# A change to a kernel

A Trainium2 kernel in raw Bass. Each change is traced through the code before it is run; then its result is given, and at the end why.

## The inputs

The reference program's inputs, by name, type and shape:

~~~text
x: float32 [1250, 512]
src: int32 [40000]
dst: int32 [40000]
edge_attr_128: float32 [40000, 128]
edge_weight: float32 [40000]
L0_gnn_wc: float32 [512, 512]
L0_gnn_wn: float32 [512, 512]
L0_gnn_bias: float32 [512]
L1_gnn_Wq: float32 [2, 512, 512]
L1_gnn_bq: float32 [2, 512]
L1_gnn_Wk: float32 [2, 512, 512]
L1_gnn_Wv: float32 [2, 512, 512]
L1_gnn_Wo: float32 [2, 512, 512]
L1_gnn_bo: float32 [2, 512]
L1_gnn_W1: float32 [2, 256, 512]
L1_gnn_b1: float32 [2, 256]
L1_gnn_W2: float32 [2, 512, 256]
L1_gnn_b2: float32 [2, 512]
L1_gnn_g1: float32 [2, 512]
L1_gnn_beta1: float32 [2, 512]
L1_gnn_g2: float32 [2, 512]
L1_gnn_beta2: float32 [2, 512]
L1_gnn_ln_g: float32 [512]
L1_gnn_ln_b: float32 [512]
L2_gnn_W: float32 [512, 512]
L2_gnn_b: float32 [512]
L3_gnn_W_edge: float32 [128, 512]
L3_gnn_b_edge: float32 [512]
L3_gnn_eps: float32 []
L3_gnn_W1: float32 [512, 1024]
L3_gnn_b1: float32 [1024]
L3_gnn_g1: float32 [1024]
L3_gnn_be1: float32 [1024]
L3_gnn_W2: float32 [1024, 512]
L3_gnn_b2: float32 [512]
L3_gnn_g2: float32 [512]
L3_gnn_be2: float32 [512]
L3_gnn_gA: float32 [512]
L3_gnn_bA: float32 [512]
L3_gnn_M1: float32 [512, 1024]
L3_gnn_M2: float32 [1024, 512]
L3_gnn_gB: float32 [512]
L3_gnn_bB: float32 [512]
~~~

## The kernel

This version passes the check below. Parts that the changes do not touch are left out, as marked.

~~~python
import concourse.bass as bass
from concourse import mybir
F32 = mybir.dt.float32
F32R = mybir.dt.float32r
F16 = mybir.dt.float16
BF16 = mybir.dt.bfloat16
I32 = mybir.dt.int32
U32 = mybir.dt.uint32
U16 = mybir.dt.uint16
ALU = mybir.AluOpType
ACT = mybir.ActivationFunctionType
AX = mybir.AxisListType.X
P = 128
N = 1250
D = 512
E = 40000
NB = -(-N // P)
NP = NB * P
KC = D // P
EC = 320
EP = E // EC
assert EP * EC == E and EP <= P
GT = 4
GE = GT * P
REC = 4
# ... lines 26 to 28 left out
NK3 = 3 * NB
NG = -(-((E + NK3 * (P - 1)) // P + NB * (GT - 1)) // (2 * GT)) * 2
NG3 = -(-(E // GE + NK3) // 2) * 2
NT, NT3 = NG * GT, NG3 * GT
TC = 4
TP = NT3 // TC
assert TP * TC == NT3 and TP <= P and NT <= 512
# ... lines 36 to 47 left out
class Steps:
    def __init__(self, nc, eng, sem):
        self.sem, self.eng, self.n = nc.alloc_semaphore(sem) if isinstance(sem, str) else sem, eng, 0
    def mark(self, ins):
        ins.then_inc(self.sem, 1)
        self.n += 1
        return self.n
    def then(self, ins):
        self.eng.wait_ge(self.sem, self.mark(ins))
class Region:
    def __init__(self, nc, start, end):
        self.nc, self.at, self.end = nc, start, end
    def take(self, name, shape, dt):
        size = {F32: 4, F32R: 4, I32: 4, U32: 4, F16: 2, BF16: 2, U16: 2}[dt]
        for n in shape[1:]:
            size *= n
        t = self.nc.alloc_sbuf_tensor_at(name, shape, dt, offset=self.at)
        self.at += -(-size // 32) * 32
        assert self.at <= self.end, (name, self.at, self.end)
        return t
class Norm:
# ... lines 69 to 74 left out
    def stats(self, dve, me, b, *rows):
        for j, piece in enumerate(rows):
            me.mark(dve.bn_stats(self.pieces[:, b, j, :], piece))
        dve.wait_ge(me.sem, me.n)
        me.mark(dve.bn_aggr(self.mean_var[:, b, :], self.pieces[:, b, 0:len(rows), :]))
    def variance(self, dve, me, ready, first=0, end=None):
        dve.wait_ge(me.sem, me.n)
        dve.tensor_scalar(self.var[:, first:end], self.mean_var[:, first:end, 1], EPS, None, ALU.add).then_inc(ready, 1)
    def invert(self, dve, me, first=0, end=None):
# ... lines 84 to 89 left out
def gate(eng, sem, value, passed):
    eng.wait_ge(sem, value)
    eng.sem_inc(passed, 1)
# ... lines 93 to 96 left out
def constants(nc, k):
    made = nc.alloc_semaphore("const_made")
    with nc.Block() as block:
        @block.gpsimd
        def _(pool):
# ... lines 102 to 109 left out
            pool.iota(k.node_row[:], pattern=[[1, NP]], base=0, channel_multiplier=0,
                      allow_small_or_imprecise_dtypes=True).then_inc(made, 1)
            pool.iota(k.row128[:], pattern=[[1, P]], base=1, channel_multiplier=0,
                      allow_small_or_imprecise_dtypes=True).then_inc(made, 1)
            pool.iota(k.row128f[:], pattern=[[1, P]], base=1, channel_multiplier=0,
                      allow_small_or_imprecise_dtypes=True).then_inc(made, 1)
            pool.iota(k.groups_row[:], pattern=[[1, NG3]], base=0, channel_multiplier=0,
                      allow_small_or_imprecise_dtypes=True).then_inc(made, 1)
            pool.iota(k.pad_rows[:], pattern=[[0, 1]], base=0, channel_multiplier=1,
                      allow_small_or_imprecise_dtypes=True).then_inc(made, 1)
            pool.iota(k.tile_of[:], pattern=[[TP, TC]], base=0, channel_multiplier=1,
                      allow_small_or_imprecise_dtypes=True).then_inc(made, 1)
            pool.wait_ge(made, 11)
            pool.tensor_copy(k.ident16[:], k.ident[:]).then_inc(made, 1)
            pool.tensor_scalar(k.pad_rows[:], k.pad_rows[:], float(last_rows(NB - 1)), 1.0, ALU.is_ge, ALU.mult).then_inc(made, 1)
            pool.wait_ge(made, 13)
MOVED = (0, 1, 3)
PARTS_OF = (lambda k, high, low, c: k.rec[0:EP, c, 0:1], lambda k, high, low, c: k.rec[0:EP, c, 1:2], lambda k, high, low, c: k.rec[0:EP, c, 3:4],
            lambda k, high, low, c: high[0:EP, c:c + 1].bitcast(F32), lambda k, high, low, c: low[0:EP, c:c + 1].bitcast(F32))
# ... lines 129 to 150 stand in the diff
    src_written, id_made = S("src_written"), S("id_made")
    rows_hot, cols_hot, cols_weighted, tile_placed, placed = S("rows_hot"), S("cols_hot"), S("cols_weighted"), S("tile_placed"), S("pe_part_placed")
    high_copied, merged, acc_cleared = S("pe_high_copied"), S("slots_merged"), S("acc_cleared")
    slots_turned, slots_copied, moves_made, tiles_moved = S("slots_turned"), S("slots_copied"), S("tile_moves_made"), S("tiles_moved")
    r = Region(nc, k.beta_end, k.acc_end)
    prefix_at = r.at
    prefix = r.take("prefix", [P, NK3, EC], F32)
    is_in_at = r.at
    is_in = r.take("is_in", [P, NK3, EC], BF16)
    xt = r.take("xt_in", [P, KC, NP], F32)
    wc = r.take("wc", [P, KC, D], F32)
    wn = r.take("wn", [P, KC, D], F32)
    bias, product = r.take("bias0", [P, D], F32), r.take("alpha_product", [P, 2, D], F32)
    r = Region(nc, prefix_at, is_in_at)
# ... lines 165 to 175 stand in the diff
    col_hot = rings.take("col_hot", [P, SHOTS, P], BF16)
    col_part = rings.take("col_part", [P, SHOTS, PARTS, P], F32R)
    r = Region(nc, k.acc_end, rings.at)
    turned_slots, dst_i3 = r.take("turned_slots", [TP, 3, TC, P], F32R), r.take("slot3_dst_i", [P, 2, NT3], I32)
    r = Region(nc, rings.at, ARENA_END)
    slots = r.take("slots3", [P, NT3, REC], F32)
    ew_s, bidx_f = r.take("ew_s", [P, EC], F32), r.take("bidx_f", [P, EC], F32)
    one_row = r.take("one_row", [P, EC], BF16)
    small, small_i = r.take("small", [P, 6, NK3], F32), r.take("small_i", [P, 2, NK3], I32)
    first_tile, tile_end, shift1 = (r.take(n, [P, NK3], F32) for n in ("first_tile", "tile_end", "shift1"))
    in_tiles, in_block, groups_b, tiles_i = (r.take("in_tiles", [P, NK3], F32), r.take("in_block", [P, NB], F32), r.take("groups_b", [P, 2, NB], F32),
                                             r.take("tiles_i", [P, 2, NK3], I32))
    chosen, new_tile = r.take("chosen", [P, TC, NK3], F32), r.take("new_tile", [P, TC], F32)
    slot_wb, pe_w = r.take("slot_wb", [P, NT3], BF16), r.take("pe_w", [P, NT3], F32)
    key_f, key_i = r.take("key_f", [P, 3, NG3], F32), r.take("key_i", [P, 2, NG3], I32)
    id_col, id_col_i = r.take("id_col", [P, 2], F32), r.take("id_col_i", [P, 3], I32)
    moves = r.take("tile_moves", [TP, TC, NT], F32R)
    ps_off, ps_tot, ps_d, ps_p = k.bank[:, 4, :], k.bank[:, 5, :], k.bank, k.bank[:, 3:3 + PARTS, 0:NT3]
    DENSE = 3
    with nc.Block() as block:
        T, OFF, TOT, GRP, GS, M = range(6)
        @block.sync
        def _(sp):
            sp.wait_ge(cleared, 4)
            sp.dma_start(dst_i[0:EP, :], a.dst.rearrange("(p c) -> p c", c=EC)).then_inc(loaded, 16)
            sp.dma_start(src_i[0:EP, :], a.src.rearrange("(p c) -> p c", c=EC)).then_inc(loaded, 16)
            sp.dma_start(ew_s[0:EP, :], a.edge_weight.rearrange("(p c) -> p c", c=EC)).then_inc(loaded, 16)
            whole = (N // P) * P
            sp.dma_start(k.alpha[:, 0:N // P, :], a.x[0:whole, :].rearrange("(b p) f -> p b f", p=P)).then_inc(x_loaded, 16)
# ... lines 205 to 219 stand in the diff
                      allow_small_or_imprecise_dtypes=True).then_inc(id_made, 1)
            pool.wait_ge(id_made, 1)
            pool.wait_ge(columns_made, 1)
            pool.tensor_scalar(k.rec[:, :, 3], k.rec[:, :, 3], id_col[:, 1:2], None, ALU.add).then_inc(id_made, 1)
            pool.wait_ge(w_high_made, 1)
            pool.tensor_tensor(ew_low[:], ew_s[:], ew_high[:].bitcast(F32), ALU.subtract).then_inc(w_low_made, 1)
            pool.wait_ge(bias_loaded, 16)
            for b in range(NB):
                pool.wait_ge(dense_copied, b + 1)
# ... lines 229 to 257 stand in the diff
                dve.wait_ge(offsets_ready, 2)
                me.mark(dve.tensor_copy(row(OFF), ps_off[:, 0:NK3]))
                me.mark(dve.tensor_scalar(in_tiles[:], ps_tot[:, 0:NK3], float(P - 1), None, ALU.add))
                me.then(dve.tensor_scalar(row(TOT), ps_tot[:, 0:NK3], float(GE - 1), None, ALU.add))
                me.then(dve.tensor_copy(small_i[:, 0, :], row(TOT)))
                me.then(dve.tensor_scalar(small_i[:, 1, :], small_i[:, 0, :], GE.bit_length() - 1, None, ALU.arith_shift_right))
                me.then(dve.tensor_copy(row(GRP), small_i[:, 1, :]))
                me.then(dve.tensor_tensor_scan(row(GS), k.ones[:, 0:NK3], row(GRP), 0.0, ALU.mult, ALU.add))
                me.then(dve.tensor_tensor(row(GS), row(GS), row(GRP), ALU.subtract))
                me.then(dve.tensor_scalar(row(M), row(GS), float(GE), -1.0, ALU.mult, ALU.add))
                me.then(dve.tensor_tensor(row(M), row(M), row(OFF), ALU.add))
                me.then(dve.tensor_tensor(counts, counts, row(M).unsqueeze(2).to_broadcast([P, NK3, EC]), ALU.add))
                me.then(dve.tensor_tensor(counts, counts, is_in[:], ALU.mult))
                me.then(dve.tensor_reduce(lin[:, 0, :], counts.rearrange("p b c -> p c b"), axis=AX, op=ALU.add))
                me.then(dve.tensor_copy(lin_i[:, 0, :], lin[:, 0, :]))
                me.mark(dve.tensor_scalar(lin_i[:, 1, :], lin_i[:, 0, :], P - 1, None, ALU.bitwise_and))
# ... lines 274 to 289 stand in the diff
            me.then(dve.tensor_scalar(id_col_i[:, 2:3], id_col_i[:, 0:1], 7, None, ALU.bitwise_and))
            me.then(dve.tensor_copy(id_col[:], id_col_i[:, 1:3]))
            me.mark(dve.tensor_scalar(id_col[:, 0:1], id_col[:, 0:1], 256.0, 1.0, ALU.mult, ALU.add))
            me.then(dve.tensor_scalar(id_col[:, 1:2], id_col[:, 1:2], 512.0, None, ALU.mult))
            dve.sem_inc(columns_made, 1)
            dve.wait_ge(loaded, 48)
            me.mark(dve.tensor_scalar(bidx[:], dst_i[:], 7, None, ALU.arith_shift_right))
            me.mark(dve.tensor_scalar(dloc[:], dst_i[:], P - 1, None, ALU.bitwise_and))
            me.mark(dve.tensor_copy(k.rec[:, :, 0], src_i[:]))
            me.then(dve.tensor_copy(k.rec[:, :, 2], ew_s[:]))
            me.mark(dve.tensor_scalar(k.rec[:, :, 1], dloc[:], id_col[:, 0:1], None, ALU.add))
            me.mark(dve.tensor_copy(bidx_f[:], bidx[:]))
# ... lines 302 to 311 stand in the diff
                dve.tensor_scalar(col_hot[0:EP, u, :], k.row128[0:EP, :], slot_row[0:EP, c:c + 1], None, ALU.is_equal).then_inc(cols_hot, 1)
                if c >= SHOTS:
                    dve.wait_ge(tile_placed, c - SHOTS + 1)
                for q, part in BY_DVE[c % 2]:
                    dve.tensor_scalar(col_part[0:EP, u, q, :], k.row128[0:EP, :], slot_row[0:EP, c:c + 1], part(k, ew_high, ew_low, c), ALU.is_equal, ALU.mult)
                dve.tensor_scalar(row_hot[0:EP, u, :], k.node_row[0:EP, 0:NT3], slot_tile[0:EP, c:c + 1], None, ALU.is_equal).then_inc(rows_hot, 1)
            key, div, col = key_f[:, 0, :], key_f[:, 1, :], key_f[:, 2, :]
            me.then(dve.tensor_scalar(key, k.groups_row[:], small[:, GS, 1:2], None, ALU.is_ge))
            for b in range(2, NK3):
                me.then(dve.scalar_tensor_tensor(key, k.groups_row[:], small[:, GS, b:b + 1], key, ALU.is_ge, ALU.add))
            me.then(dve.tensor_scalar(div, key, 171.0, None, ALU.mult))
            me.then(dve.tensor_copy(key_i[:, 0, :], div))
            me.then(dve.tensor_scalar(key_i[:, 1, :], key_i[:, 0, :], 9, None, ALU.arith_shift_right))
            me.then(dve.tensor_copy(div, key_i[:, 1, :]))
            me.then(dve.scalar_tensor_tensor(col, div, -3.0, key, ALU.mult, ALU.add))
            me.then(dve.tensor_scalar(col, col, float(C3), None, ALU.mult))
            me.then(dve.scalar_tensor_tensor(key, div, float(NP), col, ALU.mult, ALU.add))
            me.then(dve.tensor_copy(k.place3[:], key[0:1, :]))
# ... lines 330 to 333 left out
            me.then(dve.tensor_reduce(in_block[:], of_block, axis=AX, op=ALU.add))
            me.then(dve.tensor_scalar(in_block[:], in_block[:], float(GT - 1), None, ALU.add))
# ... lines 336 to 341 left out
            me.then(dve.tensor_scalar(k.blk_f[:], k.groups_row[0:1, 0:NG], first_group[0:1, 1:2], None, ALU.is_ge))
            for b in range(2, NB):
                me.then(dve.scalar_tensor_tensor(k.blk_f[:], k.groups_row[0:1, 0:NG], first_group[0:1, b:b + 1], k.blk_f[:], ALU.is_ge, ALU.add))
            me.then(dve.tensor_copy(k.blk[:], k.blk_f[:]))
            me.then(dve.tensor_scalar(first_tile[:], small[:, GS, :], float(GT), None, ALU.mult))
            me.then(dve.tensor_tensor(tile_end[:], first_tile[:], in_tiles[:], ALU.add))
            shift_b = shift1[:].rearrange("p (b t) -> p b t", t=3)
            me.then(dve.tensor_scalar(shift_b[:, :, 0], first_group, float(GT), 1.0, ALU.mult, ALU.add))
            for t in range(1, 3):
                me.then(dve.tensor_tensor(shift_b[:, :, t], shift_b[:, :, t - 1], of_block[:, :, t - 1], ALU.add))
            me.then(dve.tensor_tensor(shift1[:], shift1[:], first_tile[:], ALU.subtract))
            for c in range(TC):
                t = k.tile_of[:, c:c + 1]
                me.then(dve.tensor_scalar(chosen[:, c, :], first_tile[:], t, None, ALU.is_le))
                me.then(dve.scalar_tensor_tensor(chosen[:, c, :], tile_end[:], t, chosen[:, c, :], ALU.is_gt, ALU.mult))
                me.then(dve.scalar_tensor_tensor(chosen[:, c, :], shift1[:], t, chosen[:, c, :], ALU.add, ALU.mult))
            me.then(dve.tensor_reduce(new_tile[:], chosen[:], axis=AX, op=ALU.add))
            for c in range(TC):
                dve.tensor_scalar(moves[:, c, :], k.node_row[0:TP, 1:NT + 1], new_tile[0:TP, c:c + 1], None, ALU.is_equal).then_inc(moves_made, 1)
# ... lines 361 to 370 stand in the diff
            me.mark(dve.tensor_scalar(dst_i3[:, 1, :], dst_i3[:, 0, :], 255, None, ALU.bitwise_and))
            me.then(dve.tensor_copy(k.slot_w[:, 0, :], slot_wb[:]))
            me.mark(dve.tensor_copy(k.slot3_dst[:], dst_i3[:, 1, :]))
            me.then(dve.tensor_tensor(k.slot_w[:, 1, :], pe_w[:], k.slot_w[:, 0, :], ALU.subtract))
            me.mark(dve.tensor_tensor(k.slot3_src[:].rearrange("p (g j) -> p g j", j=GT), slots[:, :, 0].rearrange("p (g j) -> p g j", j=GT),
                                      col.unsqueeze(2).to_broadcast([P, NG3, GT]), ALU.subtract))
            me.then(dve.tensor_copy(slot_wb[:], k.slot_w[:, 1, :]))
            me.then(dve.tensor_copy(k.slot_w[:, 3, :], slot_wb[:]))
            me.then(dve.tensor_tensor(k.slot_w[:, 2, :], k.slot_w[:, 1, :], k.slot_w[:, 3, :], ALU.subtract))
            me.then(dve.tensor_copy(k.slot_w[:, 1, :], k.slot_w[:, 3, :]))
        @block.tensor
        def _(pe):
            pe.wait_ge(x_loaded, 32)
            for b in range(NB):
                if b >= DENSE:
                    pe.wait_ge(xt_copied, b - DENSE + 1)
                for c in range(KC):
                    t = pe.transpose(ps_d[:, b % DENSE, c * P:(c + 1) * P], k.alpha[:, b, c * P:(c + 1) * P], k.ident[:])
                t.then_inc(x_transposed, 1)
            pe.wait_ge(wc_loaded, 16)
            pe.wait_ge(xt_copied, NB)
            for n in range(2 * NB):
                b, w = n % NB, (wc, wn)[n // NB]
                if n == NB // 2:
                    pe.wait_ge(totals_ready, 1)
                    pe.matmul(ps_off[:, 0:NK3], k.before[:], small[:, T, :], start=True, stop=True).then_inc(offsets_ready, 1)
                    pe.matmul(ps_tot[:, 0:NK3], k.ones[:, 0:P], small[:, T, :], start=True, stop=True).then_inc(offsets_ready, 1)
                if n == NB:
                    pe.wait_ge(wn_loaded, 16)
                if n >= DENSE:
                    pe.wait_ge(dense_copied, n - DENSE + 1)
                for c in range(KC):
# ... lines 403 to 417 stand in the diff
                if q == 0:
                    pe.wait_ge(dense_copied, 2 * NB)
                for c in range(TC):
                    t = pe.transpose(ps_d[0:TP, q, c * P:(c + 1) * P], slots[:, c * TP:(c + 1) * TP, part], k.ident[:])
                t.then_inc(slots_turned, 1)
            pe.wait_ge(moves_made, TC)
            for q in range(len(MOVED)):
                pe.wait_ge(slots_copied, q + 1)
                for c in range(TC):
                    m = pe.matmul(ps_p[:, q, 0:NT], turned_slots[:, q, c, :], moves[:, c, :], start=(c == 0), stop=(c == TC - 1))
                m.then_inc(tiles_moved, 1)
        @block.scalar
        def _(act):
            for b in range(NB):
                act.wait_ge(x_transposed, b + 1)
                act.copy(xt[:, :, b * P:(b + 1) * P], ps_d[:, b % DENSE, :].rearrange("p (c n) -> p c n", c=KC)).then_inc(xt_copied, 1)
            act.wait_ge(loaded, 48)
            act.copy(ew_high[:], ew_s[:]).then_inc(w_high_made, 1)
            for n in range(2 * NB):
                act.wait_ge(dense_done, n + 1)
                if 2 <= n < NB:
                    act.wait_ge(alpha_added, 2 * (n - 2) + 1)
# ... lines 440 to 446 stand in the diff
                    act.wait_ge(tile_placed, c - SHOTS + 1)
                for q, part in BY_ACT[c % 2]:
                    last = act.activation(col_part[0:EP, u, q, :], col_hot[0:EP, u, :], ACT.Copy, scale=part(k, ew_high, ew_low, c))
                last.then_inc(cols_weighted, 1)
            act.wait_ge(placed, 1)
            act.copy(pe_w[:], ps_p[:, 3, :]).then_inc(high_copied, 1)
            acc_c = k.acc_c[:].rearrange("p b n -> p (b n)").rearrange("p (i n) -> p i n", n=512)
            for i in range(ACC_BY_ACT):
                act.activation(acc_c[:, i, :], k.node_row[:, 0:512], ACT.Copy, scale=0.0)
            for q in range(len(MOVED)):
                act.wait_ge(slots_turned, q + 1)
                act.copy(turned_slots[:, q, :, :], ps_d[0:TP, q, :].rearrange("p (c n) -> p c n", c=TC)).then_inc(slots_copied, 1)
            for q, to in enumerate((k.src_idx, k.slot_dst, k.id_idx)):
                act.wait_ge(tiles_moved, q + 1)
                act.copy(to[:], ps_p[:, q, 0:NT])
def edge_matrices(nc, k):
    S = nc.alloc_semaphore
    hots_built, chunk_done, added = S("hots_built"), S("chunk_done"), S("chunk_added")
    weighted = S("hots_weighted")
    r = Region(nc, k.acc_end, ARENA_END)
# ... lines 467 to 469 left out
    with nc.Block() as block:
        @block.vector
        def _(dve):
            def build(g, u):
                for j in range(GT):
                    t = g * GT + j
                    dve.tensor_scalar(hot_dst[:, u, j, 0, :], k.row128[:], k.slot3_dst[:, bass.ds(t, 1)], None, ALU.is_equal).then_inc(hots_built, 1)
                for j in range(GT):
                    t = g * GT + j
                    if j < 2:
                        dve.tensor_scalar(hot_dst[:, u, j, 1, :], k.row128[:], k.slot3_dst[:, bass.ds(t, 1)], k.slot_w[:, 0, bass.ds(t, 1)],
                                          ALU.is_equal, ALU.mult)
                    last = dve.tensor_scalar(hot_src[:, u, j, 0:C3], k.node_row[:, 0:C3], k.slot3_src[:, bass.ds(t, 1)], None, ALU.is_equal)
                last.then_inc(hots_built, 1)
            def add(g, u):
                to = dve.value_load(k.place3[0:1, bass.ds(g, 1)], min_val=0, max_val=(NB - 1) * NP + 2 * C3)
                dve.wait_ge(added, g * 2 + 4)
                for c, acc in enumerate((acc_c, acc_a)):
                    dve.wait_ge(chunk_done, g * 2 + c + 5)
                    rows = acc[:, bass.ds(to, C3)]
                    dve.tensor_tensor(rows, k.bank[:, 2 * u + c, 0:C3], rows, ALU.add).then_inc(added, 1)
            dve.sem_inc(added, 4)
# ... lines 492 to 500 left out
        def _(act):
            with act.Fori(0, NG3 // 2) as i:
                for u in range(2):
                    g = i * 2 + u
                    act.wait_ge(chunk_done, g * 2 + 2)
                    for j in range(GT):
                        act.wait_ge(hots_built, g * (GT + 1) + j + 1)
                        for q in (1, 2) if j < 2 else (0, 1, 2):
                            last = act.activation(hot_dst[:, u, j, 1 + q, :], hot_dst[:, u, j, 0, :], ACT.Copy,
                                                  scale=k.slot_w[:, q, bass.ds(g * GT + j, 1)])
                    last.then_inc(weighted, 1)
        @block.tensor
        def _(pe):
            pe.sem_inc(chunk_done, 4)
            with pe.Fori(0, NG3 // 2) as i:
                for u in range(2):
                    g = i * 2 + u
                    pe.wait_ge(hots_built, g * (GT + 1) + GT + 1)
                    for c, parts in enumerate(((0,), (1, 2, 3))):
# ... lines 520 to 527 left out
def transpose_weights_of_edges(nc, k):
    S = nc.alloc_semaphore
    ROWS = 3
    transposed, copied, stored, summed = S("at_transposed"), S("at_copied"), [S(f"at_stored{u}") for u in range(ROWS)], S("deg_summed")
    r = Region(nc, k.acc_end, ARENA_END)
    rows = r.take("at_rows", [P, ROWS, NP], F32)
    with nc.Block() as block:
# ... lines 535 to 559 left out
        def _(dve):
            dve.tensor_reduce(k.deg[:], k.acc_a[:], axis=AX, op=ALU.add).then_inc(summed, 1)
            dve.wait_ge(summed, 1)
def layer0(nc, k):
    S = nc.alloc_semaphore
# ... lines 565 to 567 left out
    r = Region(nc, k.acc_end - 4 * NB * NP, k.tail - 4 * KC * NP)
# ... lines 569 to 572 left out
    with nc.Block() as block:
# ... lines 574 to 607 left out
        def _(dve):
# ... lines 609 to 611 left out
            for q, (part, op, n) in enumerate(((dst_part, ALU.bitwise_and, 255), (dst_part, ALU.arith_shift_right, 8),
                                               (id_part, ALU.arith_shift_right, 9), (id_part, ALU.bitwise_and, 511))):
                me.mark(dve.tensor_scalar(bits[:, q, :], part[:], n, None, op))
            dve.wait_ge(me.sem, me.n)
            me.mark(dve.tensor_copy(k.slot_dst[:], bits[:, 0, :]))
            me.then(dve.tensor_copy(number[:], bits[:, 1:4, :]))
            me.then(dve.scalar_tensor_tensor(number[:, 1, :], number[:, 0, :], 8.0, number[:, 1, :], ALU.mult, ALU.add))
            me.then(dve.scalar_tensor_tensor(number[:, 2, :], number[:, 1, :], float(EC), number[:, 2, :], ALU.mult, ALU.add))
            me.then(dve.tensor_copy(k.id_idx[:], number[:, 2, :]))
            for s in range(NB):
                dve.wait_ge(ct_copied, s + 1)
                me.mark(dve.tensor_reduce(k.counts[:, s:s + 1], k.ct[:, s, :], axis=AX, op=ALU.add))
            dve.wait_ge(me.sem, me.n)
            me.mark(dve.tensor_copy(inv[:, 0:NB - 1], k.counts[:, 0:NB - 1]))
            me.then(dve.tensor_tensor(inv[:, NB - 1:NB], k.counts[:, NB - 1:NB], k.pad_rows[:], ALU.add))
            me.then(dve.reciprocal(inv[:], inv[:]))
            for s in range(NB):
# ... lines 629 to 632 left out
                me.mark(dve.tensor_scalar(k.mask[:, s, :], k.acc_c[:, s, :], 0.5, NEVER, ALU.is_lt, ALU.mult))
# ... lines 634 to 644 left out
def exact(pe, to, left, right, chunks, arrive=None):
    for n, c in enumerate(chunks):
        if arrive:
            arrive(c)
        pe.matmul(to, left(0, c), right(0, c), start=(n == 0), stop=False)
        pe.matmul(to, left(0, c), right(1, c), start=False, stop=False)
        m = pe.matmul(to, left(1, c), right(0, c), start=False, stop=(n == len(chunks) - 1))
# ... lines 652 to 658 left out
def project(nc, k, a, l, at):
    S = at.sem
# ... lines 661 to 667 left out
    r = Region(nc, at.temps, k.tail - 4 * KC * NP)
# ... lines 669 to 672 left out
    x_high = Region(nc, at.agg_start, at.temps).take("px_high", [P, KC, NP], F32R)
    r = Region(nc, at.val_start, at.temps)
# ... lines 675 to 678 left out
    with nc.Block() as block:
        @block.sync
        def _(sp):
            def load(j):
                sp.dma_start(rows[j][:], weights[j][bass.ds(l, 1), :, :].rearrange("l (o p) i -> p (l o) i", p=P)).then_inc(w_loaded[j], 16)
# ... lines 684 to 686 left out
            for v, n in ((a.L1_gnn_bq, KC), (a.L1_gnn_bo, KC), (a.L1_gnn_g1, KC), (a.L1_gnn_beta1, KC), (a.L1_gnn_b1, FF // P),
                         (a.L1_gnn_b2, KC), (a.L1_gnn_g2, KC), (a.L1_gnn_beta2, KC)):
                sp.dma_start(at.vec_rows[row:row + n, :], v[bass.ds(l, 1), :].rearrange("l (c p) -> (l c) p", p=P)).then_inc(v_loaded, 16)
# ... lines 690 to 793 left out
FRING = 2
# ... lines 795 to 807 left out
def gather_edge_features(nc, pool, r, k, a, l):
    S = nc.alloc_semaphore
# ... lines 810 to 813 left out
    ids = r.take("ids", [P, share * GT], U32)
    rows = r.take("feature_rows", [P, FRING, GT * ED], F32)
    parts = r.take("feature_parts", [P, 2, 2, GT * ED], F32R)
    def gather(g):
        for j in range(GT):
            pool.indirect_dma_start(out=rows[:, g % FRING, j * ED:(j + 1) * ED], out_offset=None, in_=a.edge_attr_128,
                                    in_offset=bass.IndirectOffsetOnAxis(ap=ids[:, g * GT + j:g * GT + j + 1], axis=0)).then_inc(got[g % FRING], 16)
    def split(g):
# ... lines 822 to 829 left out
        pool.dma_start(k.features_dram[bass.ds(l, 1), g * P:(g + 1) * P, :].rearrange("l p n -> (l p) n"),
                       parts[:, u, :, :].rearrange("p q n -> p (q n)").bitcast(F32)).then_inc(saved[u], 16)
    pool.tensor_copy(ids[:], k.id_idx[:, bass.ds(l * (share * GT), share * GT)]).then_inc(staged, 1)
# ... lines 833 to 841 left out
def attend(nc, k, a, l, at):
    S = at.sem
    loaded, ones_set = [[S(f"tile{u}{j}_loaded") for j in range(6)] for u in range(2)], S("key_ones_set")
# ... lines 845 to 848 left out
    r = Region(nc, at.temps, k.tail - 4 * KC * NP)
# ... lines 850 to 864 left out
    with nc.Block() as block:
# ... lines 866 to 869 left out
        def _(sp):
            for h in range(H):
# ... lines 872 to 875 left out
                for j, (to, kind) in enumerate(((keys[0:DH, u, :], 2), (keys[DH:P, u, :], 3),
                                                (queries[0:DH, u, :], 0), (queries[DH:P, u, :], 0),
                                                (keys_more[0:DH, u, :], 2), (queries_more[0:DH, u, :], 1))):
                    sp.dma_start(to.bitcast(F32), k.qk_dram[kind, p, rows, :]).then_inc(loaded[u][j], 16)
        @block.tensor
        def _(pe):
# ... lines 882 to 889 left out
            def maximum(h, b):
                u = h % 2
                if b == 0:
                    for j in range(6):
                        pe.wait_ge(loaded[u][j], 16 * (h // 2 + 1))
# ... lines 895 to 899 left out
                for at0, wide in CHUNKS:
                    to = k.bank[:, next_bank("max"), 0:wide]
                    pe.matmul(to, queries[:, u, b * P:(b + 1) * P], keys[:, u, at0:at0 + wide], start=True, stop=False)
                    pe.matmul(to, queries_more[:, u, b * P:(b + 1) * P], keys_more[:, u, at0:at0 + wide], start=False, stop=True).then_inc(scored, 1)
            def turn(h):
                pe.wait_ge(max_ready, h + 1)
                for i in range(2):
                    to = k.bank[0:3, next_bank("turn"), :].bitcast(BF16)
                    for b in range(5):
                        t = pe.transpose(to[:, b * P:(b + 1) * P], parts[:, 5 * i + b, :], k.ident16[:])
                    t.then_inc(max_turned, 1)
            def scores(h, j):
# ... lines 912 to 914 left out
                for at0, wide in CHUNKS:
                    to = k.bank[:, next_bank("exp"), 0:wide]
                    pe.matmul(to, keys[:, u, j * P:(j + 1) * P], queries[:, u, at0:at0 + wide], start=True, stop=False)
                    pe.matmul(to, keys_more[:, u, j * P:(j + 1) * P], queries_more[:, u, at0:at0 + wide], start=False, stop=True).then_inc(st_done, 1)
# ... lines 919 to 940 left out
        def _(act):
# ... lines 942 to 949 left out
            for n in range(H * NB):
                if n >= NPT:
                    act.wait_ge(pv_done, n - NPT + 1)
                for c, (at0, wide) in enumerate(CHUNKS):
# ... lines 954 to 962 left out
        def _(dve):
# ... lines 964 to 967 left out
            def maximum(h, b):
                for c, (at0, wide) in enumerate(CHUNKS):
# ... lines 970 to 976 left out
            def negate(h):
                dve.wait_ge(maxed, 3 * NB * (h + 1))
                me.then(dve.tensor_reduce(m0[:], maxes[:], axis=AX, op=ALU.max))
# ... lines 980 to 992 left out
            def finish(p, c):
# ... lines 994 to 997 left out
                over, to = inv[:, 0:at1 - at0], at.agg[:, p, at0:at1]
                me.then(dve.tensor_scalar(over, sums[:, at0:at1], 1e-16, None, ALU.add))
                me.then(dve.reciprocal(over, over))
                dve.tensor_tensor(to, to, over, ALU.mult).then_inc(pair_done, 1)
# ... lines 1002 to 1021 left out
def finish_layer(nc, k, a, l, at):
    S = at.sem
# ... lines 1024 to 1026 left out
    r = Region(nc, at.val_start, k.tail - 4 * KC * NP)
    rows = [r.take(f"wo12_rows{j}", [P, n, m], F32) for j, (n, m) in enumerate(((KC, D), (FF // P, D), (KC, FF)))]
# ... lines 1029 to 1036 left out
    with nc.Block() as block:
        @block.sync
        def _(sp):
            for j, (w, n, m) in enumerate(((a.L1_gnn_Wo, KC, D), (a.L1_gnn_W1, FP, D), (a.L1_gnn_W2, KC, FF))):
                sp.dma_start(rows[j][:], w[bass.ds(l, 1), :, :].rearrange("l (o p) i -> p (l o) i", p=P)).then_inc(w_loaded[j], 16)
        @block.tensor
        def _(pe):
            for n, (j, c, o, to) in enumerate(turns):
# ... lines 1045 to 1065 left out
        def _(act):
            for n, (j, c, o, to) in enumerate(turns):
                act.wait_ge(w_turned, n + 1)
                act.copy(to, k.bank[:, n % 2, 0:o * P]).then_inc(w_copied, 1)
# ... lines 1070 to 1101 left out
def layer1(nc, k, a):
# ... lines 1103 to 1109 left out
    r = Region(nc, k.shared_end, k.tail - 4 * KC * NP)
# ... lines 1111 to 1127 left out
def layer2(nc, k, a):
    S = nc.alloc_semaphore
# ... lines 1130 to 1138 left out
    r = Region(nc, k.x3_end, k.tail - 4 * KC * NP)
# ... lines 1140 to 1143 left out
    part = r.take("l2_part", [P, 2, D], F32)
# ... lines 1145 to 1150 left out
    r = Region(nc, k.tail, ARENA_END)
    raw, weights = r.take("at_raw", [P, TILES, NB, P], F32), r.take("at", [P, TILES, 2, NB, P], F32R)
    h_high = r.take("h_high", [P, NB, D], F32R)
    with nc.Block() as block:
        @block.sync
        def _(sp):
            sp.dma_start(x[:], k.x1_dram.rearrange("(b p) f -> p b f", p=P)).then_inc(x1_loaded, 16)
            for j, (row, v) in enumerate(((shift, a.L1_gnn_ln_b), (gain, a.L1_gnn_ln_g), (bias, a.L2_gnn_b), (b_edge, a.L3_gnn_b_edge))):
# ... lines 1159 to 1214 left out
        def _(act):
# ... lines 1216 to 1227 left out
            for n, (first, end) in enumerate(BATCHES):
# ... lines 1229 to 1244 left out
            for n, (first, end) in enumerate(last_batches):
# ... lines 1246 to 1249 left out
        def _(dve):
# ... lines 1251 to 1264 left out
            for n, (first, end) in enumerate(BATCHES):
# ... lines 1266 to 1282 left out
            for n, (first, end) in enumerate(last_batches):
                for b in range(first, end):
# ... lines 1285 to 1288 left out
                    dve.tensor_tensor(part[:, b % 2, :], k.bank[:, 6 + b % 2, :], h[:, b, :], ALU.add).then_inc(y_done, 1)
                    dve.wait_ge(y_done, b + 1)
                    dve.wait_ge(x2b_ready, b + 1)
                    me.then(dve.scalar_tensor_tensor(x[:, b, :], part[:, b % 2, :], dinv[:, b:b + 1], x[:, b, :], ALU.mult, ALU.add))
# ... lines 1293 to 1298 left out
WHOLE = (0,)
XRING = 4
SPLIT = [j for j in range(GT) if j not in WHOLE]
def edge_messages(nc, k, a):
    S = nc.alloc_semaphore
# ... lines 1304 to 1307 left out
    r = Region(nc, k.agg_end, ARENA_END)
# ... lines 1309 to 1320 left out
    with nc.Block() as block:
        @block.sync
        def _(sp):
            def load(i, u):
                sp.dma_start(ea[:, u].rearrange("p q j n -> p (q j n)").bitcast(F32),
                             features[bass.ds((i * 2 + u) * P, P), :]).then_inc(got_e[u], 16)
# ... lines 1327 to 1334 left out
        def _(pool):
            for g in range(NG):
                for j in range(GT):
# ... lines 1338 to 1340 left out
                    pool.indirect_dma_start(out=xg[:, g % XRING, j, :], out_offset=None, in_=k.table_dram,
                                            in_offset=bass.IndirectOffsetOnAxis(ap=k.src_idx[:, t:t + 1], axis=0)).then_inc(got_x[g % XRING], 16)
        @block.tensor
        def _(pe):
# ... lines 1345 to 1350 left out
            def embed(i, u):
                g = i * 2 + u
                pe.wait_ge(e_copied, g * 2 + 2)
                for j in range(GT):
                    pe.wait_ge(added_x, g * GT + GT + j + 1)
                    to, at = k.bank[:, 2 + j, :], slice(j * P, (j + 1) * P)
                    pe.matmul(to, et[:, u, 0, at], w_high[:], start=True, stop=False)
                    pe.matmul(to, et[:, u, 0, at], w_low[:], start=False, stop=False)
                    pe.matmul(to, et[:, u, 1, at], w_high[:], start=False, stop=True).then_inc(emb_done, 1)
# ... lines 1360 to 1387 left out
        def _(act):
# ... lines 1389 to 1395 left out
            def relu(i, u, first=False):
# ... lines 1397 to 1399 left out
                for j in range(GT):
                    act.wait_ge(added_x, g * GT + 2 * GT + j + 1)
                    to = whole[:, u, WHOLE.index(j), :] if j in WHOLE else high[:, u, SPLIT.index(j), :]
                    act.activation(to, msg[:, j, :], ACT.Relu).then_inc(relu_done, 1)
# ... lines 1404 to 1417 left out
        def _(dve):
# ... lines 1419 to 1442 left out
            def add_sum(g):
                to = dve.value_load(k.blk[0:1, g:g + 1], min_val=0, max_val=NB - 1) * D
                dve.wait_ge(summed, g + 1)
                dve.wait_ge(agg_added, g + 2)
                rows = agg[:, bass.ds(to, D)]
                dve.tensor_tensor(rows, k.bank[:, 6 + g % 2, :], rows, ALU.add).then_inc(agg_added, 1)
            dve.sem_inc(added_x, 2 * GT)
# ... lines 1450 to 1464 left out
def widen(nc, k, a):
    S = nc.alloc_semaphore
# ... lines 1467 to 1472 left out
    r = Region(nc, k.wide_end, ARENA_END)
# ... lines 1474 to 1479 left out
    raw = Region(nc, k.wide_end, ARENA_END).take("w31_raw", [P, KC, D2], F32)
    gelu = Region(nc, k.x3_end, k.agg_end).take("gelu31", [P, 2, 512], F32)
    h = k.agg
    plan = [("product", b) for b in range(NB)]
    for n, (_, end) in enumerate(BATCHES):
# ... lines 1485 to 1488 left out
    with nc.Block() as block:
        @block.sync
        def _(sp):
            sp.dma_start(one_eps[:], row_of(a.L3_gnn_eps)).then_inc(eps_loaded, 16)
            for j, v in enumerate((a.L3_gnn_g1, a.L3_gnn_be1)):
# ... lines 1494 to 1537 left out
        def _(act):
# ... lines 1539 to 1544 left out
            for n, (batch, c) in enumerate(turns):
# ... lines 1546 to 1603 left out
def narrow(nc, k, a, second, out):
    S, which = nc.alloc_semaphore, "ab"[second]
# ... lines 1606 to 1609 left out
    r = Region(nc, k.wide_end, ARENA_END)
# ... lines 1611 to 1619 left out
    raw = Region(nc, k.wide_end, ARENA_END).take("w32_raw" + which, [P, 2 * KC, D], F32)
# ... lines 1621 to 1624 left out
    with nc.Block() as block:
# ... lines 1626 to 1657 left out
        def _(act):
# ... lines 1659 to 1661 left out
            for step, (j, n) in enumerate(steps):
# ... lines 1663 to 1670 left out
        def _(dve):
# ... lines 1672 to 1708 left out
            for step, (j, n) in enumerate(steps):
                (first_norm, second_norm)[j](*batches[n], step)
            dve.wait_ge(result, NB)
def widen_again(nc, k, a):
    S = nc.alloc_semaphore
    w_loaded, w_high, w_low = [S(f"m1_loaded{c}") for c in range(KC)], S("m1_high"), S("m1_low")
    h_turned, h_high, h_low, done, gelu_high, gelu_low = S("ha_turned"), S("ha_high"), S("ha_low"), S("m_done"), S("m_gelu_high"), S("m_gelu_low")
    r = Region(nc, k.wide_end, ARENA_END)
# ... lines 1717 to 1720 left out
    raw = Region(nc, raw_at, ARENA_END).take("m1_raw", [P, KC, D2], F32)
    pieces = [(batch, o) for batch in range(len(BATCHES)) for o in range(2 * KC)]
    with nc.Block() as block:
# ... lines 1724 to 1728 left out
        def _(pe):
# ... lines 1730 to 1739 left out
            for n, (batch, o) in enumerate(pieces):
# ... lines 1741 to 1750 left out
        def _(act):
# ... lines 1752 to 1762 left out
            for n, (batch, o) in enumerate(pieces):
# ... lines 1764 to 1771 left out
        def _(dve):
            def low_part(b):
                dve.wait_ge(h_high, b + 1)
                dve.tensor_tensor(ht[:, b, 1, :, :], k.bank[:, b % 2, :].rearrange("p (c n) -> p c n", c=KC), ht[:, b, 0, :, :].bitcast(F32),
                                  ALU.subtract).then_inc(h_low, 1)
            for b in range(NB - 4):
                low_part(b)
            for c in range(KC):
                dve.wait_ge(w_high, c + 1)
                dve.tensor_tensor(w[:, 1, c, :], raw[:, c, :], w[:, 0, c, :].bitcast(F32), ALU.subtract).then_inc(w_low, 1)
            for b in range(NB - 4, NB):
                low_part(b)
            for n, (batch, o) in enumerate(pieces):
                first, end = BATCHES[batch]
                dve.wait_ge(gelu_high, n + 1)
                dve.tensor_tensor(k.wide_t[:, first:end, 1, o, :], gelu[:, n % 2, 0:(end - first) * P].rearrange("p (b n) -> p b n", n=P),
                                  k.wide_t[:, first:end, 0, o, :].bitcast(F32), ALU.subtract).then_inc(gelu_low, 1)
            dve.wait_ge(gelu_low, len(pieces))
class Names:
# ... lines 1791 to 1797 stand in the diff
    k.features_dram = nc.dram_tensor("features_dram", (LAYERS, NG // LAYERS * P, 2 * GT * ED), F32).ap()
    k.x1_dram = nc.dram_tensor("x1_dram", (NP, D), F32).ap()
    k.bank = nc.alloc_psum_tensor("bank", [P, 8, 512], F32)
    r = Region(nc, ARENA, ARENA_END)
    k.ident = r.take("ident", [P, P], F32)
    k.row128f = r.take("row128f", [P, P], F32)
    k.blk = r.take("blk", [1, NG], I32)
    k.slot_dst = r.take("slot_dst", [P, NT], F32)
    k.src_idx = r.take("src_idx", [P, NT], U32)
    k.deg = r.take("deg", [P, NB], F32)
    k.late_start = r.at
    k.before = r.take("before", [P, P], F32)
    k.ones = r.take("ones", [P, P], F32)
    k.node_row = r.take("node_row", [P, NP], F16)
    k.row128 = r.take("row128", [P, P], F16)
    k.groups_row = r.take("groups_row", [P, NG3], F32)
    k.id_idx = r.take("id_idx", [P, NT], U32)
    k.ident16 = r.take("ident16", [P, P], BF16)
# ... lines 1816 to 1821 left out
    k.rec = r.take("rec", [P, EC, REC], F32)
    k.slot3_src, k.slot3_dst = r.take("slot3_src", [P, NT3], F32), r.take("slot3_dst", [P, NT3], F32)
    k.slot_w_at = r.at
    k.slot_w = r.take("slot_w", [P, 4, NT3], F32)
# ... lines 1826 to 1832 left out
    r = Region(nc, k.tail, ARENA_END)
# ... lines 1834 to 1845 left out
    r = Region(nc, k.late_start, ARENA_END)
# ... lines 1847 to 1865 left out
def kernel(**inputs):
# ... lines 1867 to 1871 left out
    for name in _INS:
# ... lines 1873 to 1875 left out
        a.__dict__[name] = nc.dram_tensor(f"in_{name}", array.shape, mybir.dt.from_np(array.dtype), kind="ExternalInput").ap()
    out = nc.dram_tensor("out_0", (N, D), F32, kind="ExternalOutput").ap()
    program(nc, a, out)
    return run_bass_kernel_spmd(nc, [arrays], core_ids=[0]).results[0]["out_0"]
~~~

## The check

Each version is built for the chip and then run in the instruction-level simulator with its race detector on. The run must end, and the outputs must be finite and agree with the reference within bounds. A version can fail by a data race, a semaphore race, a deadlock, NaN or inf, wrong values, a read of memory that it has not written, or a refusal by the build. The simulator fills memory that was never written with NaN and refuses most reads of bytes that still belong to an earlier tile.

## Change 1, to the kernel above

~~~diff
--- before.py
+++ after.py
@@ -129,22 +129,12 @@
 BY_DVE = ((list(enumerate(PARTS_OF))[0:1]), (list(enumerate(PARTS_OF))[0:2]))
 BY_ACT = ((list(enumerate(PARTS_OF))[1:]), (list(enumerate(PARTS_OF))[2:]))
 ACC_BY_ACT = NB * NP // 512
-PE_COLS = 184
 PARTS = 5
 SHOTS = 3
-def scatter_edges(pool, first, edge_pos, rec, slots_dram, slots, scattered):
-    for n, c in enumerate(range(first, EC)):
-        i, u = n // 16, n // 8 % 2
-        if n % 8 == 0 and i:
-            pool.wait_ge(scattered[u], 128 * i)
-        pool.indirect_dma_start(
-            out=slots_dram, out_offset=bass.IndirectOffsetOnAxis(ap=edge_pos[:, c:c + 1], axis=0),
-            in_=rec[:, c, :], in_offset=None, bounds_check=slots - 1, oob_is_err=False).then_inc(scattered[u], 16)
 def sort_edges(nc, k, a):
     S = nc.alloc_semaphore
-    cleared, loaded, prefilled = S("edges_cleared"), S("edges_loaded"), S("slots_prefilled")
-    pads_made, totals_ready, offsets_ready, pos_ready = S("pads_made"), S("totals_ready"), S("offsets_ready"), S("pos_ready")
-    scattered, read_back = [S(f"scattered3{u}") for u in range(2)], S("read_back3")
+    cleared, loaded = S("edges_cleared"), S("edges_loaded")
+    totals_ready, offsets_ready, pos_ready = S("totals_ready"), S("offsets_ready"), S("pos_ready")
     x_loaded, wc_loaded, wn_loaded, x_transposed, xt_copied = S("x_loaded"), S("wc_loaded"), S("wn_loaded"), S("x_transposed"), S("xt_copied")
     dense_done, dense_copied, alpha_added, bias_loaded = S("dense0_done"), S("dense0_copied"), S("alpha_added"), S("bias0_loaded")
     columns_made, w_high_made, w_low_made = S("id_columns_made"), S("ew_high_made"), S("ew_low_made")
@@ -165,11 +155,10 @@
     src_i, dst_i = r.take("src_i", [P, EC], I32), r.take("dst_i", [P, EC], I32)
     bidx, dloc, third = r.take("bidx", [P, EC], I32), r.take("dloc", [P, EC], I32), r.take("third", [P, EC], F32)
     bucket3 = r.take("bucket3", [P, EC], F32)
-    pads = Region(nc, is_in_at - 4 * NT3 * REC, is_in_at).take("pads", [P, NT3, REC], F32)
     r = Region(nc, is_in_at, k.acc_end)
     lin_i, lin = r.take("lin_i", [P, 3, EC], I32), r.take("lin", [P, 3, EC], F32)
     r = Region(nc, k.slot_w_at, k.slot_w_end)
-    slot_row, slot_tile, pos3 = r.take("slot_row", [P, EC], F32), r.take("slot_tile", [P, EC], F32), r.take("pos3", [P, EC], U32)
+    slot_row, slot_tile = r.take("slot_row", [P, EC], F32), r.take("slot_tile", [P, EC], F32)
     ew_high, ew_low = r.take("ew_high", [P, EC], F32R), r.take("ew_low", [P, EC], F32R)
     rings = Region(nc, k.acc_end, ARENA_END)
     row_hot = rings.take("row_hot", [P, SHOTS, NT3], F32R)
@@ -205,15 +194,7 @@
             sp.dma_start(k.alpha[0:N - whole, N // P, :], a.x[whole:N, :]).then_inc(x_loaded, 16)
             sp.dma_start(wc[:], a.L0_gnn_wc.rearrange("(c p) n -> p c n", p=P)).then_inc(wc_loaded, 16)
             sp.dma_start(wn[:], a.L0_gnn_wn.rearrange("(c p) n -> p c n", p=P)).then_inc(wn_loaded, 16)
-            sp.wait_ge(pads_made, 1)
-            sp.dma_start(k.slots3_dram.rearrange("(p t) w -> p (t w)", p=P),
-                         pads[:].rearrange("p t w -> p (t w)")).then_inc(prefilled, 16)
             sp.dma_start(bias[:], row_of(a.L0_gnn_bias)).then_inc(bias_loaded, 16)
-            for u in range(2):
-                sp.wait_ge(scattered[u], 16 * len([n for n in range(EC - PE_COLS) if n // 8 % 2 == u]))
-            sp.dma_start(slots[:].rearrange("p t w -> p (t w)"),
-                         k.slots3_dram.rearrange("(p t) w -> p (t w)", p=P)).then_inc(read_back, 16)
-            sp.wait_ge(read_back, 16)
         @block.gpsimd
         def _(pool):
             pool.iota(k.rec[:, :, 3], pattern=[[1, EC]], base=0, channel_multiplier=0,
@@ -229,29 +210,21 @@
                 pool.tensor_tensor(k.alpha[:, b, :], k.alpha[:, b, :], product[:, b % 2, :], ALU.add).then_inc(alpha_added, 1)
                 pool.wait_ge(alpha_added, 2 * b + 1)
                 pool.tensor_tensor(k.alpha[:, b, :], k.alpha[:, b, :], bias[:], ALU.add).then_inc(alpha_added, 1)
-            pool.wait_ge(id_made, 2)
-            pool.wait_ge(pos_ready, 1)
-            pool.wait_ge(prefilled, 16)
-            scatter_edges(pool, PE_COLS, pos3, k.rec, k.slots3_dram, P * NT3, scattered)
             pool.wait_ge(dense_copied, 2 * NB)
             pool.wait_ge(xt_copied, NB)
             pool.wait_ge(alpha_added, 2 * NB)
             pool.memset(k.acc_a[:].rearrange("p b n -> p (b n)"), 0.0).then_inc(acc_cleared, 1)
-            for u in range(2):
-                pool.wait_ge(scattered[u], 16 * len([n for n in range(EC - PE_COLS) if n // 8 % 2 == u]))
         @block.vector
         def _(dve):
             me = Steps(nc, dve, "sort_dve")
             def row(j):
                 return small[:, j, :]
-            def place(bucket, to):
+            def place(bucket):
                 for b in range(NK3):
                     me.mark(dve.tensor_scalar(is_in[:, b, :], bucket[:], float(b), None, ALU.is_equal))
                 dve.wait_ge(me.sem, me.n)
                 counts = prefix[:]
                 for b in range(NK3):
-                    if b == NK3 * 3 // 4:
-                        dve.wait_ge(prefilled, 16)
                     me.mark(dve.tensor_tensor_scan(counts[:, b, :], one_row[:], is_in[:, b, :], 0.0, ALU.mult, ALU.add))
                 dve.wait_ge(me.sem, me.n)
                 dve.tensor_copy(row(T), counts[:, :, EC - 1]).then_inc(totals_ready, 1)
@@ -274,16 +247,12 @@
                 me.then(dve.tensor_scalar(lin_i[:, 2, :], lin_i[:, 0, :], 7, None, ALU.arith_shift_right))
                 me.mark(dve.tensor_copy(lin[:, 1, :], lin_i[:, 1, :]))
                 me.then(dve.tensor_copy(slot_tile[:], lin_i[:, 2, :]))
-                me.mark(dve.scalar_tensor_tensor(lin[:, 2, :], lin[:, 1, :], float(NT3), slot_tile[:], ALU.mult, ALU.add))
-                me.then(dve.tensor_scalar(lin[:, 0, :], bidx_f[:], float(NB), float(16 * P * NT3), ALU.is_ge, ALU.mult))
-                me.then(dve.tensor_tensor(lin[:, 2, :], lin[:, 2, :], lin[:, 0, :], ALU.add))
-                dve.tensor_copy(to[:], lin[:, 2, :]).then_inc(pos_ready, 1)
+                dve.sem_inc(pos_ready, 1)
                 me.then(dve.tensor_scalar(slot_row[:], lin[:, 1, :], 1.0, None, ALU.add))
             dve.memset(dst_i[:], NP).then_inc(cleared, 1)
             dve.memset(src_i[:], 0).then_inc(cleared, 1)
             dve.memset(ew_s[:], 0.0).then_inc(cleared, 1)
             dve.memset(k.alpha[:, NB - 1, :], 0.0).then_inc(cleared, 1)
-            dve.memset(pads[:], 0.0).then_inc(pads_made, 1)
             me.mark(dve.memset(one_row[:], 1.0))
             me.then(dve.tensor_copy(id_col_i[:, 0:1], k.tile_of[:, 0:1]))
             me.mark(dve.tensor_scalar(id_col_i[:, 1:2], id_col_i[:, 0:1], 3, None, ALU.arith_shift_right))
@@ -302,10 +271,10 @@
             me.then(dve.tensor_scalar(third[:], k.rec[:, :, 0], float(C3), None, ALU.is_ge))
             me.then(dve.scalar_tensor_tensor(third[:], k.rec[:, :, 0], float(2 * C3), third[:], ALU.is_ge, ALU.add))
             me.then(dve.scalar_tensor_tensor(bucket3[:], bidx_f[:], 3.0, third[:], ALU.mult, ALU.add))
-            place(bucket3, pos3)
+            place(bucket3)
             dve.wait_ge(id_made, 2)
             dve.wait_ge(w_low_made, 1)
-            for c in range(PE_COLS):
+            for c in range(EC):
                 u = c % SHOTS
                 if c >= SHOTS:
                     dve.wait_ge(cols_weighted, c - SHOTS + 1)
@@ -361,10 +330,8 @@
             dve.wait_ge(placed, 1)
             dve.wait_ge(high_copied, 1)
             me.then(dve.tensor_tensor(pe_w[:], ps_p[:, 4, :], pe_w[:], ALU.add))
-            dve.wait_ge(read_back, 16)
             for q, part in enumerate(MOVED):
-                dve.tensor_tensor(slots[:, :, part], ps_p[:, q, :], slots[:, :, part], ALU.add).then_inc(merged, 1)
-            me.then(dve.tensor_tensor(pe_w[:], slots[:, :, 2], pe_w[:], ALU.add))
+                dve.tensor_copy(slots[:, :, part], ps_p[:, q, :]).then_inc(merged, 1)
             dve.wait_ge(merged, len(MOVED))
             me.mark(dve.tensor_copy(dst_i3[:, 0, :], slots[:, :, 1]))
             me.then(dve.tensor_copy(slot_wb[:], pe_w[:]))
@@ -403,15 +370,15 @@
                     m = pe.matmul(ps_d[:, n % DENSE, :], xt[:, c, b * P:(b + 1) * P], w[:, c, :], start=(c == 0), stop=(c == KC - 1))
                 m.then_inc(dense_done, 1)
             pe.wait_ge(pos_ready, 1)
-            for c in range(PE_COLS):
+            for c in range(EC):
                 u = c % SHOTS
                 pe.wait_ge(rows_hot, c + 1)
                 pe.wait_ge(cols_weighted, c + 1)
                 for q in range(PARTS):
-                    m = pe.matmul(ps_p[:, q, :], col_part[0:EP, u, q, :], row_hot[0:EP, u, :], start=(c == 0), stop=(c == PE_COLS - 1))
+                    m = pe.matmul(ps_p[:, q, :], col_part[0:EP, u, q, :], row_hot[0:EP, u, :], start=(c == 0), stop=(c == EC - 1))
                 m.then_inc(tile_placed, 1)
-                if c == PE_COLS - 1:
-                    pe.wait_ge(tile_placed, PE_COLS)
+                if c == EC - 1:
+                    pe.wait_ge(tile_placed, EC)
                     pe.sem_inc(placed, 2)
             for q, part in enumerate(MOVED):
                 pe.wait_ge(merged, q + 1)
@@ -440,7 +407,7 @@
                 act.copy(product[:, n % 2, :] if n < NB else k.beta[:, n - NB, :], ps_d[:, n % DENSE, :]).then_inc(dense_copied, 1)
             act.wait_ge(id_made, 2)
             act.wait_ge(w_low_made, 1)
-            for c in range(PE_COLS):
+            for c in range(EC):
                 u = c % SHOTS
                 act.wait_ge(cols_hot, c + 1)
                 if c >= SHOTS:
@@ -1791,7 +1758,6 @@
     pass
 def program(nc, a, out):
     k = Names()
-    k.slots3_dram = nc.dram_tensor("slots3_dram", (P * NT3, REC), F32).ap()
     k.at_dram = nc.dram_tensor("at_dram", (NB, P, NB, P), F32).ap()
     k.table_dram = nc.dram_tensor("table_dram", (NP, D), F32).ap()
     k.qk_dram = nc.dram_tensor("qk_dram", (4, HP, P, NP), F32).ap()
~~~

### Trace

1. Diff in order.
- Module level: `PE_COLS = 184` and `scatter_edges` go.
- Semaphores `prefilled`, `pads_made`, `scattered`, `read_back` go.
- Buffers `pads` and `pos3` go.
- sync: the prefill store, the scattered waits, and the read-back into `slots` go; the bias load comes earlier.
- gpsimd: waits on `id_made` 2, `pos_ready` 1 and `prefilled` 16, the scatter, and the closing scattered waits go. The `acc_a` memset stays.
- vector `place`: loses its `prefilled` wait and the position arithmetic; `pos_ready` becomes a `sem_inc`.
- vector, tensor, scalar: column loops run to EC = 320.
- vector merge: copies PSUM into `slots` instead of adding; the `slots[:, :, 2]` add to `pe_w` goes.
- program: `slots3_dram` goes.

2. Numbers: NB = 10, NP = 1280, NK3 = 30, EC = 320, EP = 125, SHOTS = 3. In 320 trips, c = 0 uses u = 0; c = 3 waits `cols_weighted` 1 and `tile_placed` 1; c = 319 uses u = 1 and waits 317. PE at c = 319 waits `rows_hot` 320 and `cols_weighted` 320; each engine supplies one increment a trip. `start` falls at c = 0, `stop` at c = 319, then `tile_placed` reaches 320. The rings close.

3. Does any column read lack data at c ≥ 184? `slot_row`, `slot_tile`, `ew_high`, `ew_low` and `k.rec` are all 320 wide and written whole. `BY_DVE[c % 2]` and `BY_ACT[c % 2]` together cover all five parts for either parity. Closed.

4. Does `slots` lack a writer now? Parts 0, 1, 3 are written by `dve.tensor_copy(slots[:, :, part], ps_p[:, q, :])`, each with `merged` +1. The transposes read `MOVED` parts after `merged` q+1, and `dst_i3` reads part 1 after `merged` 3. Part 2 was read only by the removed `pe_w` add. The weight is high plus low from banks 6 and 7, into `pe_w`. VectorE may read PSUM and write SBUF. The whole edge set passes through PE, so the values are complete.

5. Does `pos_ready` fire early? The line before is `me.then(dve.tensor_copy(slot_tile[:], ...))`, whose completion is waited on, so a sequencer increment after it is sound. `slot_row` is written by `me.then` before the column loop on the same queue. The only remaining printed waiter is PE. Closed.

6. `pads` lay at the end of `prefix`, and DVE waited for `prefilled` 16 at b = 22 before overwriting it. Both the alias and its reader are gone, so that wait has nothing left to protect.

7. Bias load: `bias` has its own span in the dense area. The earlier issue meets no printed user but the pool add after `bias_loaded` 16. Closed.

8. The pool memset. It now stands directly behind:
`pool.wait_ge(dense_copied, 2 * NB)`, `pool.wait_ge(xt_copied, NB)`, `pool.wait_ge(alpha_added, 2 * NB)`.
The removed `pool.wait_ge(pos_ready, 1)` stood ahead of it. Question: which bytes of `acc_a` did that wait protect?

9. Arena bytes from `beta_end`: `prefix` 30·320·4 = 38400, so 0..38400. `is_in` 30·320·2 = 19200, so 38400..57600. `xt` 20480 to 78080, `wc` to 86272, `wn` to 94464, `bias` to 96512, `product` to 100608. These must fit before `acc_end`. `lin_i` and `lin` take 38400..46080. The allocations of `acc_c` and `acc_a` are left out. One F32 [P, NB, NP] array takes 51200 bytes, two take 102400, which matches a region able to hold 100608. `layer0` starts a scratch region at `acc_end - 4*NB*NP` while still reading `k.acc_c`, which puts `acc_a` in the last 51200 bytes, about 51200..102400. That covers `is_in` bytes 51200..57600: (51200 − 38400)/640 = 20, so rows 20 to 29. Were `acc_a` first instead, it would cover `prefix` and most of `is_in`, including `lin`, so the overlap exists in that order too.

10. Last read of `is_in`: in `place`, `me.then(dve.tensor_tensor(counts, counts, is_in[:], ALU.mult))`, after `dve.wait_ge(offsets_ready, 2)`. Does any of the three waits imply it?
- `dense_copied` 20: ACT copies after `dense_done`. PE at n = 5 waits `totals_ready` 1, which DVE raises before that multiply. PE issues the two small matmuls and goes on for n = 5 to 19 with `dense_copied`, `wn_loaded` only. Nothing waits for DVE after the totals.
- `xt_copied` 10: transposes and ACT copies only; no DVE step of `place`.
- `alpha_added` 20: incremented by pool itself behind `dense_copied`, `bias_loaded`.
- Earlier pool waits, `columns_made` and `w_high_made`, are met before `place` runs.
So no edge runs from the multiply to the memset.

11. Could the order of events save it? After the totals DVE has the offset work, a 9600-element add and the multiply; PE has 15 dense groups of four fp32 matmuls. The multiply may finish first, so wrong values are not certain, but that is timing, not order. The Trainium skill, in the overview, states that engines run in parallel and are synchronised only through semaphores, and calls unsynced access to one memory a real hazard. Its SBUF page makes the DVE/GpSimd port a lock for one instruction, which gives no data order.

12. Other users of the area: the ACT fill of `acc_c` waits `placed`, which follows the columns and hence all of `place`. `xt`, `wc`, `wn`, `product` readers are complete by `dense_copied` 20 and `alpha_added` 20. Only the `acc_a` memset lost its guard.

13. Weighing: column loops, merge and values hold. The unordered pair is DVE's read of `is_in` rows 20..29 and the pool memset of `acc_a`, exposed by the removed `pos_ready` wait. The forecast is a data race reported there; the remaining doubt is the unprinted placement of `acc_a`.

Verdict before the run: it fails with a data race (chance of passing: 7 in 100).

### Result

The version failed with a data race.

~~~text
RaceCondition: Single-core race (core 0)
WRITE(acc_a_74) without proper synchronization with prior op READ(is_in_112) which is DVE instruction #93, but this WRITE is only synchronized with DVE instructions through #81.
Prior Instruction I-338 : DVE TensorTensor wait:S[sort_dve]>=87 out=[dt.float32@prefix_111_set:[[9600, 128], [1, 9600]]] in=[dt.float32@prefix_111_set:[[9600, 128], [1, 9600]], dt.bfloat16@is_in_112_set:[[9600, 128], [1, 9600]]] op=AluOpType.mult  update:S[sort_dve]++1
Current Instruction I-221 :  PL Memset wait:S[alpha_added]>=20 out=[dt.float32@acc_a_74_set:[[12800, 128], [1, 12800]]] mode=Const constant=0  update:S[acc_cleared]++1
~~~

## Trying a fix

Step 10 found it: instruction #93, I-338, is the `counts` by `is_in` multiply, and I-221 is the `acc_a` memset, whose wait `alpha_added` >= 20 covers DVE only through #81. A repair must order it after the multiply, as the dropped `pos_ready` wait did.

~~~diff
--- before.py
+++ after.py
@@ -214,4 +214,5 @@
             pool.wait_ge(xt_copied, NB)
             pool.wait_ge(alpha_added, 2 * NB)
+            pool.wait_ge(pos_ready, 1)
             pool.memset(k.acc_a[:].rearrange("p b n -> p (b n)"), 0.0).then_inc(acc_cleared, 1)
         @block.vector
~~~

DVE waits for the multiply before it raises `pos_ready`, so the memset now follows the last read of `is_in`. Pool has finished all its `alpha_added` work by then, so no cycle closes, and a second waiter at 1 needs no new count. The later read of `lin` for `slot_row` was equally unordered in the passing kernel. The left-out placement of `acc_a` and a race hidden behind the first remain small risks. Chance of passing: 90 in 100.

The patched version passed the check.

The run confirms that the restored wait closes the reported race and lets the kernel finish with correct values; the patched version was not run on a chip. The patch cures the fault and keeps the whole change, giving up only the freedom to clear `acc_a` before `pos_ready` rises. That `acc_a` misses `lin` is borne out by the pass, since `slot_row` reads `lin` unordered with the memset, though the allocations are left out.

## Why change 1 failed

The rule comes from the race message and from the Trainium skill's overview: engines run in parallel, synchronise only through semaphores, and unsynced access to one memory is a real hazard. Before the change, `pool.wait_ge(pos_ready, 1)` ahead of the scatter also protected the memset. A chip is exposed too: if the memset came first, `is_in` rows would be zeroed and edge positions lost; whether timing brings that about is not run.

The trace in hindsight. The forecast of a data race before the first run was right. Step 10 decided it: "no edge runs from the multiply to the memset".

One aside there is false: "`columns_made` and `w_high_made`, are met before `place` runs". ACT raises `w_high_made` only after ten `xt_copied` copies and `loaded` 48, and no printed wait orders that before `place` begins. It carries no `place` step either, so the finding stands.

Step 9 placed `acc_a` by inference from left-out allocations. The result settles that it overlaps `is_in`. The patched version makes the order with `acc_a` last likely: placed first it would also cover `lin`, and `slot_row` reads `lin[:, 1, :]` after `pos_ready` rises.

To carry over. When a change deletes a block from one engine's queue, list each wait deleted with it and check whether a later access on that queue relied on it, also one to bytes aliased under another name; trace how far into the other engine's queue each remaining wait reaches.
